# A change to a kernel

A Trainium2 kernel in raw Bass. Each change is traced through the code before it is run; then its result is given, and at the end why.

## The inputs

The reference program's inputs, by name, type and shape:

~~~text
x: float32 [16, 128, 128]
ctx_1024: float32 [16, 128, 128]
L0_xattn_igate_w: float32 [8, 384]
L0_xattn_igate_b: float32 [8]
L0_xattn_fgate_w: float32 [8, 384]
L0_xattn_fgate_b: float32 [8]
L0_xattn_ln_scale: float32 [128]
L0_ffn_k0: bool [256, 512]
L0_ffn_k1: bool [512, 512]
L0_ffn_k2: bool [512, 128]
L0_ffn_s0: float32 []
L0_ffn_s1: float32 []
L0_ffn_s2: float32 []
~~~

## The kernel

This version passes the check below.

~~~python
from contextlib import ExitStack
import concourse.bass as bass
from concourse import mybir
F32 = mybir.dt.float32
F16 = mybir.dt.float16
U8 = mybir.dt.uint8
ALU = mybir.AluOpType
ACT = mybir.ActivationFunctionType
B, S, D = 16, 128, 128
NH = 8
DH = D // NH
GB = 4
NG = B // GB
FFN_LAG = GB + 2
SLOTS = B + FFN_LAG + 1
F = 512
FT = F // 128
VW = 32
ONE = DH
TOK = GB * S
LN_EPS = 1e-5
EPS = 1e-6
LOWEST = -3.0e38
NEVER = 1e30
QK_SCALE = 1.0 / DH ** 0.5
X2_SCALE = 2.0 ** 12
W0_SCALE = 2.0 ** -4
W1_SCALE = 2.0 ** -9
OUT_SCALE = 8.0 / (X2_SCALE * W0_SCALE * W1_SCALE)
def ffn_of_slot(n):
    f, r = divmod(n - FFN_LAG, GB)
    early, late = (([(f - 1, 8)], [(f, 0), (f, 1)]), ([(f, 2), (f, 3)], [(f, 4)]),
                   ([(f, 5)], [(f, 6)]), ([(f, 7)], []))[r]
    return tuple([(i, m) for i, m in part if 0 <= i < NG] for part in (early, late))
def xattn_ffn(nc, x, ctx_in, igate_w, igate_b, fgate_w, fgate_b, ln_scale, k0, k1, k2, s0, s1, s2, running_max, out):
    with ExitStack() as stack:
        def sb(name, shape, dt=F32):
            return stack.enter_context(nc.sbuf_tensor(name, shape, dt))
        def ps(name, shape, dt=F32):
            return stack.enter_context(nc.psum_tensor(name, shape, dt))
        def sem(name):
            return stack.enter_context(nc.semaphore(name))
        ident = sb("ident", [128, 128])
        ident16 = sb("ident16", [128, 128], F16)
        gate_rows = sb("gate_rows", [2 * NH, 3 * D])
        wq = sb("wq", [128, 2, VW])
        wkv = sb("wkv", [128, 2, VW])
        gate_b = sb("gate_b", [128, 2])
        lns = sb("lns", [128, D])
        minus_half = sb("minus_half", [128, 1])
        s_in = sb("s_in", [128, 3])
        s_work = sb("s_work", [128, 8])
        k0_in = sb("k0_in", [128, 2, F], U8)
        k1_in = sb("k1_in", [128, FT, F], U8)
        k2_in = sb("k2_in", [128, FT, D], U8)
        w0 = sb("w0", [128, F], F16)
        w1 = sb("w1", [128, FT, F], F16)
        w2 = sb("w2", [128, FT, D], F16)
        xs = sb("xs", [128, B, D])
        cs_in = sb("cs_in", [128, B, D])
        vals = sb("vals", [128, 2, GB, NH, VW])
        xn = sb("xn", [128, 2 * GB, D])
        st_q = sb("st_q", [128, 2, 6])
        mv_q = sb("mv_q", [128, 2, 2])
        ve_q = sb("ve_q", [128, 2])
        rs_q = sb("rs_q", [128, 2])
        qcT = sb("qcT", [128, 2, GB, 2, S])
        q_heads = sb("q_heads", [128, 2, GB, NH, S])
        f_min = sb("f_min", [128, S])
        f_abs = sb("f_abs", [128, S])
        f_exp = sb("f_exp", [128, S])
        f_ln = sb("f_ln", [128, S])
        cumf = sb("cumf", [128, S])
        a_row = sb("a_row", [128, S])
        max_row = sb("max_row", [128, 2, S])
        m_row = sb("m_row", [128, S])
        aT = sb("aT", [128, 2, GB, VW])
        em = sb("em", [128, 2, GB, VW])
        maxb = sb("maxb", [128, 2, GB, NH, S])
        dmat = sb("dmat", [128, 2, NH, S])
        cmat = sb("cmat", [128, 2, NH, S])
        oT = sb("oT", [128, 2, 2, S])
        den = sb("den", [128, 2, NH])
        hatt = sb("hatt", [128, 2, D])
        st_h = sb("st_h", [128, 2, 6])
        mv_h = sb("mv_h", [128, 2, 2])
        ve_h = sb("ve_h", [128, 2])
        rs_h = sb("rs_h", [128, 2])
        hsc = sb("hsc", [128, 2, D])
        x1 = sb("x1", [128, 3, GB, D])
        st_x = sb("st_x", [128, 2, 6])
        mv_x = sb("mv_x", [128, 2, 2])
        ve_x = sb("ve_x", [128, 2])
        rs_x = sb("rs_x", [128, 2])
        x2 = sb("x2", [128, 2, D])
        x2p = sb("x2p", [128, 2, 2, D], F16)
        x2T = sb("x2T", [128, 2, TOK], F16)
        h1 = sb("h1", [128, FT, 2, TOK], F16)
        h2 = sb("h2", [128, FT, 2, TOK], F16)
        outb = sb("outb", [128, 2, GB, D])
        pT = ps("pT", [128, 2, 2, S])
        pG = ps("pG", [128, 4, S])
        pS = ps("pS", [128, NH, S])
        pO = ps("pO", [128, 4, S])
        pX = ps("pX", [128, 2, TOK], F16)
        pF = [ps(f"pF{i}", [128, TOK], F32) for i in range(2)]
        ctx_loaded = [sem(f"ctx_loaded{g}") for g in range(NG)]
        x_loaded = [sem(f"x_loaded{g}") for g in range(NG)]
        gatew_loaded = sem("gatew_loaded")
        gateb_loaded = sem("gateb_loaded")
        ffnw_loaded = sem("ffnw_loaded")
        lns_loaded = sem("lns_loaded")
        consts_ready = sem("consts_ready")
        q_heads_cleared = sem("q_heads_cleared")
        cleared = sem("cleared")
        gatew_turned = sem("gatew_turned")
        gatew_ready = sem("gatew_ready")
        ffnw_ready = sem("ffnw_ready")
        q_stats = sem("q_stats")
        q_rstd = sem("q_rstd")
        xn_ready = sem("xn_ready")
        vals_ready = sem("vals_ready")
        turned = sem("turned")
        turned_out = sem("turned_out")
        gates_ready = sem("gates_ready")
        f_min_ready = sem("f_min_ready")
        f_ln_ready = sem("f_ln_ready")
        max_ready = sem("max_ready")
        m_ready = sem("m_ready")
        am_turned = sem("am_turned")
        am_ready = sem("am_ready")
        max_stored = sem("max_stored")
        max_spread = [[sem(f"max_spread{p}{j}") for j in range(GB)] for p in range(2)]
        heads_spread = [sem(f"heads_spread{p}") for p in range(2)]
        scores_ready = sem("scores_ready")
        exp_ready = sem("exp_ready")
        masked = sem("masked")
        c_ready = sem("c_ready")
        pv_ready = sem("pv_ready")
        oT_ready = sem("oT_ready")
        o_turned = sem("o_turned")
        o_read = sem("o_read")
        h_stats = sem("h_stats")
        h_rstd = sem("h_rstd")
        x_stats = sem("x_stats")
        x_rstd = sem("x_rstd")
        x1_ready = sem("x1_ready")
        x2_ready = sem("x2_ready")
        x2_high = sem("x2_high")
        x2_low = sem("x2_low")
        x2_turned = sem("x2_turned")
        x2T_ready = sem("x2T_ready")
        ffn_sums = sem("ffn_sums")
        ffn_high = sem("ffn_high")
        ffn_low = sem("ffn_low")
        out_ready = sem("out_ready")
        out_stored = [sem(f"out_stored{p}") for p in range(2)]
        dve_own = sem("dve_own")
        act_own = sem("act_own")
        pool_own = sem("pool_own")
        def group_rows(dram, g):
            return dram[GB * g:GB * (g + 1)].rearrange("b s d -> s b d")
        def store(sp, g):
            sp.wait_ge(out_ready, g + 1)
            sp.dma_start(group_rows(out, g), outb[:, g % 2]).then_inc(out_stored[g % 2], 16)
        block = stack.enter_context(nc.Block())
        @block.sync
        def _(sp):
            def load(g):
                sp.dma_start(xs[:, GB * g:GB * (g + 1)], group_rows(x, g)).then_inc(x_loaded[g], 16)
                if g:
                    sp.dma_start(cs_in[:, GB * g:GB * (g + 1)], group_rows(ctx_in, g)).then_inc(ctx_loaded[g], 16)
            load(0)
            sp.wait_ge(cleared, 1)
            for j in range(GB):
                for n, bias in enumerate((igate_b, fgate_b)):
                    sp.dma_start(gate_b[32 * j:32 * j + NH, n:n + 1],
                                 bias.rearrange("(h a) -> h a", a=1)).then_inc(gateb_loaded, 16)
            load(1)
            for k_dram, k_in in ((k0, k0_in), (k1, k1_in), (k2, k2_in)):
                sp.dma_start(k_in[:, :, :], k_dram.rearrange("(c p) n -> p c n", p=128)).then_inc(ffnw_loaded, 16)
            def spread_heads(g):
                if g == 0:
                    sp.wait_ge(q_heads_cleared, 1)
                if g >= 2:
                    sp.wait_ge(scores_ready, 2 * GB * (g - 1))
                sp.wait_ge(turned_out, GB // 2 * (g + 1))
                for h in range(NH):
                    sp.dma_start(q_heads[DH * h:DH * (h + 1), g % 2, :, h],
                                 qcT[DH * h:DH * (h + 1), g % 2, :, 0]).then_inc(heads_spread[g % 2], 16)
            for g in range(NG):
                spread_heads(g)
                p = g % 2
                sp.wait_ge(max_ready, g + 1)
                for j in range(GB):
                    sp.dma_start(running_max[g, j], max_row[32 * j:32 * j + NH, p, :]).then_inc(max_stored, 16)
                sp.wait_ge(max_stored, 16 * GB * (g + 1))
                if g >= 2:
                    sp.wait_ge(exp_ready, GB * (g - 1))
                for j in range(GB):
                    sp.dma_start(maxb[:, p, j],
                                 running_max[g:g + 1, j].broadcast_to([128, NH, S])).then_inc(max_spread[p][j], 16)
                if g == 0:
                    load(2)
                    load(3)
            for g in range(NG):
                store(sp, g)
            for p in range(2):
                sp.wait_ge(out_stored[p], 16 * (NG // 2))
        @block.tensor
        def _(pe):
            def turn(pair):
                n = 2 * pair
                g = n // GB
                if n % GB == 0:
                    pe.wait_ge(ctx_loaded[g], 16)
                pe.wait_ge(xn_ready, n + 2)
                if pair >= 1:
                    pe.wait_ge(turned_out, pair)
                for i in range(2):
                    pe.transpose(pT[:, i, 0], xn[:, (n + i) % (2 * GB)], ident[:, :])
                    last = pe.transpose(pT[:, i, 1], cs_in[:, n + i], ident[:, :])
                last.then_inc(turned, 1)
            def gates(g):
                if g == 0:
                    pe.wait_ge(gatew_ready, 1)
                else:
                    pe.wait_ge(am_ready, g)
                pe.wait_ge(turned_out, GB // 2 * (g + 1))
                for n in range(2):
                    for part, w in enumerate((wq, wkv)):
                        for j in range(GB):
                            last = pe.matmul(pG[32 * j:32 * j + VW, n], w[:, n, :], qcT[:, g % 2, j, part],
                                             start=(part == 0), stop=(part == 1))
                last.then_inc(gates_ready, 1)
            def turn_am(g):
                pe.wait_ge(m_ready, g + 1)
                pe.transpose(pG[:, 2], a_row[:, :], ident[:, :])
                pe.transpose(pG[:, 3], m_row[:, :], ident[:, :]).then_inc(am_turned, 1)
            def scores(n):
                g, j = divmod(n, GB)
                if j == 0:
                    pe.wait_ge(heads_spread[g % 2], 16 * NH * (g // 2 + 1))
                for half in range(2):
                    if n >= 1:
                        pe.wait_ge(c_ready, 2 * (n - 1) + half + 1)
                    pe.matmul(pS[:, 4 * half:4 * half + 4].rearrange("p h s -> p (h s)"), qcT[:, g % 2, j, 1],
                              q_heads[:, g % 2, j, 4 * half:4 * half + 4].rearrange("p h s -> p (h s)"),
                              start=True, stop=True).then_inc(scores_ready, 1)
            def weigh(n):
                pe.wait_ge(vals_ready, n + 1)
                if n >= 1:
                    pe.wait_ge(o_read, n)
                for half in range(2):
                    pe.wait_ge(c_ready, 2 * n + half + 1)
                    for i in range(4):
                        h = 4 * half + i
                        last = pe.matmul(pO[32 * i:32 * i + VW, half], vals[:, n // GB % 2, n % GB, h],
                                         cmat[:, n % 2, h], start=True, stop=True)
                last.then_inc(pv_ready, 1)
            def turn_o(n):
                pe.wait_ge(oT_ready, n + 1)
                for half in range(2):
                    last = pe.transpose(pO[:, 2 + half], oT[:, n % 2, half], ident[:, :])
                last.then_inc(o_turned, 1)
            def turn_x2(n):
                g, j = divmod(n, GB)
                if j == 0 and g >= 1:
                    pe.wait_ge(x2T_ready, g)
                pe.wait_ge(x2_high, n + 1)
                pe.wait_ge(x2_low, n + 1)
                for part in range(2):
                    last = pe.transpose(pX[:, part, S * j:S * (j + 1)], x2p[:, n % 2, part], ident16[:, :])
                last.then_inc(x2_turned, 1)
            def ffn(f, m):
                if m == 2 * FT:
                    pe.wait_ge(ffn_low, 2 * FT * (f + 1))
                elif m >= 2:
                    pe.wait_ge(ffn_low, 2 * FT * f + m - 1)
                elif f >= 1 and m == 0:
                    pe.wait_ge(ffn_low, 2 * FT * f - 1)
                elif f >= 1:
                    pe.wait_ge(out_ready, f)
                bank = pF[m % 2][:, :]
                if m < FT:
                    if m == 0:
                        pe.wait_ge(ffnw_ready, 1)
                        pe.wait_ge(x2T_ready, f + 1)
                    for part in range(2):
                        last = pe.matmul(bank, w0[:, 128 * m:128 * (m + 1)], x2T[:, part],
                                         start=(part == 0), stop=(part == 1))
                elif m < 2 * FT:
                    for k in range(FT):
                        pe.wait_ge(ffn_low, 2 * FT * f + k + 1)
                        for part in range(2):
                            last = pe.matmul(bank, w1[:, k, 128 * (m - FT):128 * (m - FT + 1)], h1[:, k, part],
                                             start=(k == 0 and part == 0), stop=(k == FT - 1 and part == 1))
                else:
                    for j in range(GB):
                        for k in range(FT):
                            for part in range(2):
                                last = pe.matmul(pF[1][:, D * j:D * (j + 1)], h2[:, k, part, S * j:S * (j + 1)],
                                                 w2[:, k], start=(k == 0 and part == 0),
                                                 stop=(k == FT - 1 and part == 1))
                last.then_inc(ffn_sums, 1)
            pe.wait_ge(consts_ready, 1)
            pe.wait_ge(gatew_loaded, 32)
            for part in range(3):
                last = pe.transpose(pG[:, part, 0:2 * NH], gate_rows[:, D * part:D * (part + 1)],
                                    ident[0:2 * NH, 0:2 * NH])
            last.then_inc(gatew_turned, 1)
            turn(0)
            turn(1)
            gates(0)
            turn_am(0)
            for n in range(SLOTS):
                g, k = divmod(n, GB)
                prepare = n < B and g + 1 < NG
                if n < B:
                    scores(n)
                if 0 <= n - 1 < B:
                    weigh(n - 1)
                if 0 <= n - 3 < B:
                    turn_x2(n - 3)
                if prepare and k == 0:
                    turn(2 * (g + 1))
                if prepare and k == 1:
                    gates(g + 1)
                early, late = ffn_of_slot(n)
                for f, m in early[:1]:
                    ffn(f, m)
                if 0 <= n - 1 < B:
                    turn_o(n - 1)
                if prepare and k == 2:
                    turn_am(g + 1)
                for f, m in early[1:] + late:
                    ffn(f, m)
                if prepare and k == 0:
                    turn(2 * (g + 1) + 1)
        @block.scalar
        def _(act):
            own = [0]
            def step(ins):
                own[0] += 1
                ins.then_inc(act_own, 1)
                act.wait_ge(act_own, own[0])
            def turn_out(pair):
                g, j = divmod(2 * pair, GB)
                act.wait_ge(turned, pair + 1)
                if j == 0 and g >= 2:
                    act.wait_ge(scores_ready, 2 * GB * (g - 1))
                act.copy(qcT[:, g % 2, j:j + 2], pT[:, :]).then_inc(turned_out, 1)
            def gate_logs(g):
                act.wait_ge(f_min_ready, g + 1)
                step(act.activation(f_abs[:, :], pG[:, 1], ACT.Abs, bias=gate_b[:, 1:2]))
                step(act.activation(f_exp[:, :], f_abs[:, :], ACT.Exp, scale=-1.0))
                act.activation(f_ln[:, :], f_exp[:, :], ACT.Ln, bias=1.0).then_inc(f_ln_ready, 1)
            def gate_out(g):
                act.wait_ge(am_turned, g + 1)
                if g >= 2:
                    act.wait_ge(o_read, GB * (g - 1))
                act.copy(aT[:, g % 2].rearrange("p j h -> p (j h)"), pG[:, 2])
                e = em[:, g % 2].rearrange("p j h -> p (j h)")
                step(act.activation(e, pG[:, 3], ACT.Exp, scale=-1.0))
                act.activation(e, e, ACT.Copy, bias=EPS).then_inc(am_ready, 1)
            def decay(n, heads):
                if n >= B:
                    return
                g, j = divmod(n, GB)
                if heads[0] == 0:
                    act.wait_ge(am_ready, g + 1)
                    act.wait_ge(masked, n + 1)
                    if n >= 2:
                        act.wait_ge(c_ready, 2 * (n - 1))
                for h in heads:
                    last = act.activation(dmat[:, n % 2, h], maxb[:, g % 2, j, h], ACT.Exp,
                                          bias=aT[:, g % 2, j, h:h + 1], scale=-1.0)
                if heads[-1] == NH - 1:
                    last.then_inc(exp_ready, 1)
            def take_o(n):
                act.wait_ge(pv_ready, n + 1)
                if n >= 2:
                    act.wait_ge(o_turned, n - 1)
                act.copy(oT[:, n % 2], pO[:, 0:2]).then_inc(oT_ready, 1)
            def x2_take_high(n):
                act.wait_ge(x2_ready, n + 1)
                if n >= 2:
                    act.wait_ge(x2_turned, n - 1)
                act.copy(x2p[:, n % 2, 0], x2[:, n % 2]).then_inc(x2_high, 1)
            def high(f, m):
                if m == 2 * FT:
                    return
                act.wait_ge(ffn_sums, (2 * FT + 1) * f + m + 1)
                dst = h1 if m < FT else h2
                if m == 0 and f >= 1:
                    act.wait_ge(ffn_sums, (2 * FT + 1) * f)
                act.activation(dst[:, m % FT, 0], pF[m % 2][:, :], ACT.Relu).then_inc(ffn_high, 1)
            act.preload_act_table_set("natural_log_exp_and_others")
            act.dma_start(cs_in[:, 0:GB], group_rows(ctx_in, 0)).then_inc(ctx_loaded[0], 16)
            act.dma_start(gate_rows[0:NH, :], igate_w).then_inc(gatew_loaded, 16)
            act.dma_start(gate_rows[NH:2 * NH, :], fgate_w).then_inc(gatew_loaded, 16)
            act.dma_start(lns[:, :], ln_scale.rearrange("(a d) -> a d", a=1).broadcast_to([128, D])).then_inc(lns_loaded, 16)
            for i, s in enumerate((s0, s1, s2)):
                act.dma_start(s_in[:, i:i + 1], s.rearrange("(a d) -> a d", a=1).broadcast_to([128, 1])).then_inc(ffnw_loaded, 16)
            act.wait_ge(consts_ready, 1)
            turn_out(0)
            turn_out(1)
            act.wait_ge(gateb_loaded, 16 * 2 * GB)
            gate_logs(0)
            gate_out(0)
            decay(0, range(NH))
            for n in range(SLOTS):
                g, k = divmod(n, GB)
                prepare = n < B and g + 1 < NG
                for f, m in ffn_of_slot(n - 1)[1]:
                    high(f, m)
                decay(n + 1, range(0, 3))
                if 0 <= n - 1 < B:
                    take_o(n - 1)
                if 0 <= n - 2 < B:
                    x2_take_high(n - 2)
                if prepare and k == 0:
                    turn_out(2 * (g + 1))
                if prepare and k == 1:
                    gate_logs(g + 1)
                decay(n + 1, range(3, 6))
                if prepare and k == 2:
                    gate_out(g + 1)
                for f, m in ffn_of_slot(n)[0]:
                    high(f, m)
                decay(n + 1, range(6, NH))
                if prepare and k == 0:
                    turn_out(2 * (g + 1) + 1)
        @block.vector
        def _(dve):
            own = [0]
            def mark(ins):
                own[0] += 1
                ins.then_inc(dve_own, 1)
                return own[0]
            def step(ins):
                dve.wait_ge(dve_own, mark(ins))
            def q_statistics(n):
                if n >= B:
                    return None
                if n % GB == 0:
                    dve.wait_ge(x_loaded[n // GB], 16)
                return mark(dve.bn_stats(st_q[:, n % 2], xs[:, n]))
            def q_moments(n, stats):
                if n >= B:
                    return
                dve.wait_ge(dve_own, stats)
                if n >= 2:
                    dve.wait_ge(q_rstd, n - 1)
                dve.bn_aggr(mv_q[:, n % 2], st_q[:, n % 2]).then_inc(q_stats, 1)
            def norm_q(n):
                if n >= B:
                    return
                dve.wait_ge(q_rstd, n + 1)
                dve.wait_ge(q_stats, n + 1)
                if n >= 2 * GB and n % 2 == 0:
                    dve.wait_ge(turned, (n - 2 * GB) // 2 + 1)
                dve.tensor_scalar(xn[:, n % (2 * GB)], xs[:, n], mv_q[:, n % 2, 0:1], rs_q[:, n % 2:n % 2 + 1],
                                  ALU.subtract, ALU.mult).then_inc(xn_ready, 1)
            def forget_min(g):
                dve.wait_ge(gates_ready, g + 1)
                if g == 0:
                    dve.wait_ge(gateb_loaded, 16 * 2 * GB)
                dve.tensor_scalar(f_min[:, :], pG[:, 1], gate_b[:, 1:2], 0.0, ALU.add, ALU.min).then_inc(f_min_ready, 1)
            def gate_scans(g):
                dve.wait_ge(f_ln_ready, g + 1)
                dve.wait_ge(f_min_ready, g + 1)
                step(dve.tensor_tensor_scan(cumf[:, :], f_min[:, :], f_ln[:, :], 0.0, ALU.add, ALU.subtract))
                if g >= 1:
                    dve.wait_ge(am_turned, g)
                step(dve.scalar_tensor_tensor(out=a_row[:, :], in0=pG[:, 0], scalar=gate_b[:, 0:1], in1=cumf[:, :],
                                              op0=ALU.add, op1=ALU.subtract))
                if g >= 2:
                    dve.wait_ge(max_stored, 16 * GB * (g - 1))
                dve.tensor_tensor_scan(max_row[:, g % 2], a_row[:, :], a_row[:, :], LOWEST,
                                       ALU.max, ALU.max).then_inc(max_ready, 1)
                dve.wait_ge(max_ready, g + 1)
                dve.tensor_tensor(m_row[:, :], cumf[:, :], max_row[:, g % 2], ALU.add).then_inc(m_ready, 1)
            def make_c(n):
                dve.wait_ge(exp_ready, n + 1)
                if n >= 2:
                    dve.wait_ge(pv_ready, n - 1)
                for half in range(2):
                    part = slice(4 * half, 4 * half + 4)
                    dve.wait_ge(scores_ready, 2 * n + half + 1)
                    dve.scalar_tensor_tensor(out=cmat[:, n % 2, part].rearrange("p h s -> p (h s)"),
                                             in0=pS[:, part].rearrange("p h s -> p (h s)"), scalar=QK_SCALE,
                                             in1=dmat[:, n % 2, part].rearrange("p h s -> p (h s)"),
                                             op0=ALU.mult, op1=ALU.mult).then_inc(c_ready, 1)
            def by_head(n):
                return pO[:, 2:4].rearrange("p a (i v) -> p (a i) v", v=VW)
            def normalizer_1(n):
                dve.wait_ge(o_turned, n + 1)
                dve.wait_ge(am_ready, n // GB + 1)
                return mark(dve.scalar_tensor_tensor(out=den[:, n % 2], in0=by_head(n)[:, :, ONE], scalar=EPS,
                                                     in1=em[:, n // GB % 2, n % GB, 0:NH],
                                                     op0=ALU.subtract, op1=ALU.max, reverse0=True))
            def normalizer_2(n, before):
                dve.wait_ge(dve_own, before)
                return mark(dve.scalar_tensor_tensor(out=den[:, n % 2], in0=by_head(n)[:, :, ONE], scalar=EPS,
                                                     in1=den[:, n % 2], op0=ALU.add, op1=ALU.max))
            def normalizer_3(n, before):
                dve.wait_ge(dve_own, before)
                return mark(dve.reciprocal(den[:, n % 2], den[:, n % 2]))
            def head_out(n, before):
                dve.wait_ge(dve_own, before)
                dve.tensor_tensor(hatt[:, n % 2].rearrange("p (h d) -> p h d", d=DH), by_head(n)[:, :, 0:DH],
                                  den[:, n % 2].unsqueeze(2).broadcast_to([128, NH, DH]), ALU.mult).then_inc(o_read, 1)
            def h_statistics(n):
                dve.wait_ge(o_read, n + 1)
                return mark(dve.bn_stats(st_h[:, n % 2], hatt[:, n % 2]))
            def h_moments(n, before):
                dve.wait_ge(dve_own, before)
                dve.bn_aggr(mv_h[:, n % 2], st_h[:, n % 2]).then_inc(h_stats, 1)
            def h_centred(n):
                if n == 0:
                    dve.wait_ge(lns_loaded, 16)
                dve.wait_ge(h_stats, n + 1)
                return mark(dve.scalar_tensor_tensor(out=hsc[:, n % 2], in0=hatt[:, n % 2], scalar=mv_h[:, n % 2, 0:1],
                                                     in1=lns[:, :], op0=ALU.subtract, op1=ALU.mult))
            def residual(n, before):
                g, j = divmod(n, GB)
                if j == 0 and g >= 3:
                    dve.wait_ge(out_ready, g - 2)
                dve.wait_ge(dve_own, before)
                dve.wait_ge(h_rstd, n + 1)
                dve.scalar_tensor_tensor(out=x1[:, g % 3, j], in0=hsc[:, n % 2], scalar=rs_h[:, n % 2:n % 2 + 1],
                                         in1=xs[:, n], op0=ALU.mult, op1=ALU.add).then_inc(x1_ready, 1)
            def x_statistics(n):
                dve.wait_ge(x1_ready, n + 1)
                return mark(dve.bn_stats(st_x[:, n % 2], x1[:, n // GB % 3, n % GB]))
            def x_moments(n, before):
                dve.wait_ge(dve_own, before)
                dve.bn_aggr(mv_x[:, n % 2], st_x[:, n % 2]).then_inc(x_stats, 1)
            def norm_x(n):
                e = n % 2
                dve.wait_ge(x_rstd, n + 1)
                dve.wait_ge(x_stats, n + 1)
                if n >= 2:
                    dve.wait_ge(x2_low, n - 1)
                dve.tensor_scalar(x2[:, e], x1[:, n // GB % 3, n % GB], mv_x[:, e, 0:1], rs_x[:, e:e + 1],
                                  ALU.subtract, ALU.mult).then_inc(x2_ready, 1)
            def take_x2T(g):
                dve.wait_ge(x2_turned, GB * (g + 1))
                if g >= 1:
                    dve.wait_ge(ffn_sums, (2 * FT + 1) * (g - 1) + FT)
                dve.tensor_copy(x2T[:, :, :], pX[:, :, :]).then_inc(x2T_ready, 1)
            def low(f, m):
                if m == 2 * FT:
                    dve.wait_ge(ffn_sums, (2 * FT + 1) * (f + 1))
                    if f >= 2:
                        dve.wait_ge(out_stored[f % 2], 16 * (f // 2))
                    dve.scalar_tensor_tensor(out=outb[:, f % 2].rearrange("p j d -> p (j d)"), in0=pF[1][:, :],
                                             scalar=s_work[:, 7:8], in1=x1[:, f % 3].rearrange("p j d -> p (j d)"),
                                             op0=ALU.mult, op1=ALU.add).then_inc(out_ready, 1)
                    return
                dve.wait_ge(ffn_high, 2 * FT * f + m + 1)
                dst = h1 if m < FT else h2
                dve.scalar_tensor_tensor(out=dst[:, m % FT, 1], in0=pF[m % 2][:, :], scalar=0.0, in1=dst[:, m % FT, 0],
                                         op0=ALU.max, op1=ALU.subtract).then_inc(ffn_low, 1)
            def ffn_weights():
                dve.wait_ge(ffnw_loaded, 16 * 6)
                step(dve.tensor_scalar(s_work[:, 0:2], s_in[:, 0:2], 0.0, 2.0, ALU.is_ge, ALU.mult))
                step(dve.tensor_scalar(s_work[:, 0:2], s_work[:, 0:2], 1.0, None, ALU.subtract))
                step(dve.tensor_tensor(s_work[:, 2:4], s_work[:, 0:2], s_in[:, 0:2], ALU.mult))
                step(dve.tensor_scalar(s_work[:, 4:5], s_work[:, 0:1], W0_SCALE, None, ALU.mult))
                step(dve.tensor_scalar(s_work[:, 5:6], s_work[:, 1:2], 2.0 * W1_SCALE, None, ALU.mult))
                step(dve.tensor_scalar(s_work[:, 6:7], s_work[:, 1:2], W1_SCALE, None, ALU.mult))
                step(dve.tensor_tensor(s_work[:, 7:8], s_work[:, 2:3], s_work[:, 3:4], ALU.mult))
                step(dve.tensor_tensor(s_work[:, 7:8], s_work[:, 7:8], s_in[:, 2:3], ALU.mult))
                step(dve.tensor_scalar(s_work[:, 7:8], s_work[:, 7:8], OUT_SCALE, None, ALU.mult))
                step(dve.tensor_tensor(w0[:, :], k0_in[:, 0], k0_in[:, 1], ALU.subtract))
                step(dve.tensor_scalar(w0[:, :], w0[:, :], s_work[:, 4:5], None, ALU.mult))
                step(dve.tensor_scalar(w1[:, :, :], k1_in[:, :, :], s_work[:, 5:6], s_work[:, 6:7],
                                       ALU.mult, ALU.subtract))
                dve.tensor_scalar(w2[:, :, :], k2_in[:, :, :], 2.0, 1.0, ALU.mult, ALU.subtract).then_inc(ffnw_ready, 1)
            def gate_cols(part):
                return pG[:, part, 0:2 * NH].rearrange("p (n h) -> p n h", n=2)
            step(dve.memset(gate_b[:, :], 0.0))
            step(dve.memset(wq[:, :, :], 0.0))
            dve.memset(wkv[:, :, :], 0.0).then_inc(cleared, 1)
            dve.wait_ge(cleared, 1)
            dve.wait_ge(gatew_turned, 1)
            step(dve.tensor_copy(wq[:, :, 0:NH], gate_cols(0)))
            step(dve.tensor_copy(wkv[:, :, 0:NH], gate_cols(1)))
            dve.tensor_tensor(wkv[:, :, 0:NH], gate_cols(2), wkv[:, :, 0:NH], ALU.add).then_inc(gatew_ready, 1)
            q_moments(0, q_statistics(0))
            for n in range(1, GB):
                q_moments(n, q_statistics(n))
                norm_q(n - 1)
            norm_q(GB - 1)
            forget_min(0)
            gate_scans(0)
            for n in range(GB, 2 * GB):
                q_moments(n, q_statistics(n))
                if n > GB:
                    norm_q(n - 1)
            ffn_weights()
            for n in range(SLOTS):
                g, k = divmod(n, GB)
                prepare = n < B and g + 1 < NG
                before = ffn_of_slot(n - 1)[1]
                early, late = ffn_of_slot(n)
                behind = 0 <= n - 1 < B
                if n < B:
                    make_c(n)
                for f, m in before:
                    low(f, m)
                if 0 <= n - 2 < B:
                    norm_x(n - 2)
                if (n - FFN_LAG) % GB == 0 and 0 <= (n - FFN_LAG) // GB < NG:
                    take_x2T((n - FFN_LAG) // GB)
                if prepare and k == 1:
                    forget_min(g + 1)
                q_at = q_statistics(n + 2 * GB)
                if behind:
                    at = normalizer_1(n - 1)
                norm_q(n + 2 * GB - 1)
                if behind:
                    at = normalizer_2(n - 1, at)
                q_moments(n + 2 * GB, q_at)
                if behind:
                    at = normalizer_3(n - 1, at)
                    head_out(n - 1, at)
                for f, m in early[:1]:
                    low(f, m)
                if behind:
                    at = h_statistics(n - 1)
                    h_moments(n - 1, at)
                    at = h_centred(n - 1)
                for f, m in early[1:]:
                    low(f, m)
                if behind:
                    residual(n - 1, at)
                    at = x_statistics(n - 1)
                    x_moments(n - 1, at)
                if prepare and k == 1:
                    gate_scans(g + 1)
        @block.gpsimd
        def _(pool):
            own = [0]
            def step(ins):
                own[0] += 1
                ins.then_inc(pool_own, 1)
                pool.wait_ge(pool_own, own[0])
            def rstd(dst, var, work, scale):
                step(pool.tensor_scalar(work, var, LN_EPS, scale, ALU.add, ALU.mult))
                return pool.tensor_tensor(dst, work, minus_half[:, :], ALU.pow)
            def q_scale(n):
                if n >= B:
                    return
                e = n % 2
                pool.wait_ge(q_stats, n + 1)
                if n >= 2:
                    pool.wait_ge(xn_ready, n - 1)
                rstd(rs_q[:, e:e + 1], mv_q[:, e, 1:2], ve_q[:, e:e + 1], 1.0).then_inc(q_rstd, 1)
            def take_values(n):
                if n >= B:
                    return
                g, j = divmod(n, GB)
                if j == 0:
                    pool.wait_ge(ctx_loaded[g], 16)
                if n >= 2 * GB:
                    pool.wait_ge(pv_ready, n - 2 * GB + 1)
                pool.tensor_copy(vals[:, g % 2, j, :, 0:DH], cs_in[:, n].rearrange("p (h d) -> p h d", d=DH)).then_inc(vals_ready, 1)
            def mask(n):
                if n >= B:
                    return
                g, j = divmod(n, GB)
                pool.wait_ge(max_spread[g % 2][j], 16 * (g // 2 + 1))
                pool.affine_select(out=maxb[:, g % 2, j], in_=maxb[:, g % 2, j], compare_op=ALU.is_ge, fill=NEVER,
                                   base=0, pattern=[[0, NH], [1, S]], channel_multiplier=-1).then_inc(masked, 1)
            def h_scale(n):
                e = n % 2
                pool.wait_ge(h_stats, n + 1)
                if n >= 2:
                    pool.wait_ge(x1_ready, n - 1)
                rstd(rs_h[:, e:e + 1], mv_h[:, e, 1:2], ve_h[:, e:e + 1], 1.0).then_inc(h_rstd, 1)
            def x_scale(n):
                e = n % 2
                pool.wait_ge(x_stats, n + 1)
                if n >= 2:
                    pool.wait_ge(x2_ready, n - 1)
                rstd(rs_x[:, e:e + 1], mv_x[:, e, 1:2], ve_x[:, e:e + 1], X2_SCALE ** -2).then_inc(x_rstd, 1)
            def x2_take_low(n):
                pool.wait_ge(x2_high, n + 1)
                pool.tensor_tensor(x2p[:, n % 2, 1], x2[:, n % 2], x2p[:, n % 2, 0], ALU.subtract).then_inc(x2_low, 1)
            step(pool.memset(minus_half[:, :], -0.5))
            step(pool.memset(ident[:, :], 0.0))
            step(pool.affine_select(out=ident[:, :], in_=ident[:, :], compare_op=ALU.not_equal, fill=1.0, base=0,
                                    pattern=[[-1, 128]], channel_multiplier=1))
            step(pool.tensor_copy(ident16[:, :], ident[:, :]))
            step(pool.memset(vals[:, :, :, :, DH:VW], 0.0))
            pool.memset(vals[:, :, :, :, ONE:ONE + 1], 1.0).then_inc(consts_ready, 1)
            pool.memset(q_heads[:, :, :, :, :], 0.0).then_inc(q_heads_cleared, 1)
            pool.wait_ge(consts_ready, 1)
            for n in range(GB):
                q_scale(n)
            for n in range(GB):
                take_values(n)
            for n in range(GB, 2 * GB):
                q_scale(n)
            mask(0)
            mask(1)
            for n in range(SLOTS):
                k = n % GB
                if k < 2:
                    mask(n + 2)
                elif k == 3:
                    mask(n + 1)
                q_scale(n + 2 * GB)
                if 0 <= n - 2 < B:
                    x2_take_low(n - 2)
                if 0 <= n - 1 < B:
                    h_scale(n - 1)
                    x_scale(n - 1)
                if k == 3:
                    mask(n + 2)
                take_values(n + GB)
_INS = ['x', 'ctx_1024', 'L0_xattn_igate_w', 'L0_xattn_igate_b', 'L0_xattn_fgate_w', 'L0_xattn_fgate_b',
        'L0_xattn_ln_scale', 'L0_ffn_k0', 'L0_ffn_k1', 'L0_ffn_k2', 'L0_ffn_s0', 'L0_ffn_s1', 'L0_ffn_s2']
def kernel(**inputs):
    import numpy as np
    import concourse.bacc as bacc
    from concourse.bass_utils import run_bass_kernel_spmd
    nc = bacc.Bacc("TRN2", target_bir_lowering=False, num_devices=1)
    arrays, args = {}, []
    for name in _INS:
        a = np.ascontiguousarray(inputs[name])
        arrays[f"in_{name}"] = a
        args.append(nc.dram_tensor(f"in_{name}", a.shape, mybir.dt.from_np(a.dtype), kind="ExternalInput").ap())
    running_max = nc.dram_tensor("running_max", [NG, GB, NH, S], F32, kind="Internal").ap()
    out = nc.dram_tensor("out", [B, S, D], F32, kind="ExternalOutput").ap()
    xattn_ffn(nc, *args, running_max, out)
    result = run_bass_kernel_spmd(nc, [arrays], core_ids=[0])
    return result.results[0]["out"]
~~~

## The check

Each version is built for the chip and then run in the instruction-level simulator with its race detector on. The run must end, and the outputs must be finite and agree with the reference within bounds. A version can fail by a data race, a semaphore race, a deadlock, NaN or inf, wrong values, a read of memory that it has not written, or a refusal by the build. The simulator fills memory that was never written with NaN and refuses most reads of bytes that still belong to an earlier tile. The race detector takes semaphore waits and drains, with what follows from them, as order. Queue order serves between TensorE's matmuls and transposes, except in the row-tile case below; on another engine it does not order a compute instruction's write after an earlier compute instruction's read, whatever the distance. It also counts as data races, when nothing orders them, two engines on one PSUM bank and 32-partition quadrant, reads included; two matmuls from different row tiles of one tiling mode into one bank and quadrant; and two Pool instructions in which different Q7 cores both read or both write the same 16 partitions, the cores being counted from each operand's start partition. A wait on an engine's compute instruction covers its earlier compute instructions. Most reads of SBUF or PSUM bytes last written under another tensor's name are refused, padding included.

## Change 1, to the kernel above

~~~diff
--- before.py
+++ after.py
@@ -166,19 +166,21 @@
         block = stack.enter_context(nc.Block())
         @block.sync
         def _(sp):
-            def load(g):
+            def load_x(g):
                 sp.dma_start(xs[:, GB * g:GB * (g + 1)], group_rows(x, g)).then_inc(x_loaded[g], 16)
-                if g:
-                    sp.dma_start(cs_in[:, GB * g:GB * (g + 1)], group_rows(ctx_in, g)).then_inc(ctx_loaded[g], 16)
-            load(0)
+            def load_ctx(g):
+                sp.dma_start(cs_in[:, GB * g:GB * (g + 1)], group_rows(ctx_in, g)).then_inc(ctx_loaded[g], 16)
+            load_x(0)
             sp.wait_ge(cleared, 1)
             for j in range(GB):
                 for n, bias in enumerate((igate_b, fgate_b)):
                     sp.dma_start(gate_b[32 * j:32 * j + NH, n:n + 1],
                                  bias.rearrange("(h a) -> h a", a=1)).then_inc(gateb_loaded, 16)
-            load(1)
+            load_x(1)
+            load_ctx(1)
             for k_dram, k_in in ((k0, k0_in), (k1, k1_in), (k2, k2_in)):
                 sp.dma_start(k_in[:, :, :], k_dram.rearrange("(c p) n -> p c n", p=128)).then_inc(ffnw_loaded, 16)
+            load_x(2)
             def spread_heads(g):
                 if g == 0:
                     sp.wait_ge(q_heads_cleared, 1)
@@ -201,8 +203,9 @@
                     sp.dma_start(maxb[:, p, j],
                                  running_max[g:g + 1, j].broadcast_to([128, NH, S])).then_inc(max_spread[p][j], 16)
                 if g == 0:
-                    load(2)
-                    load(3)
+                    load_ctx(2)
+                    load_x(3)
+                    load_ctx(3)
             for g in range(NG):
                 store(sp, g)
             for p in range(2):
@@ -313,9 +316,12 @@
             turn(1)
             gates(0)
             turn_am(0)
+            turn(2)
+            turn(3)
             for n in range(SLOTS):
                 g, k = divmod(n, GB)
                 prepare = n < B and g + 1 < NG
+                early, late = ffn_of_slot(n)
                 if n < B:
                     scores(n)
                 if 0 <= n - 1 < B:
@@ -323,20 +329,19 @@
                 if 0 <= n - 3 < B:
                     turn_x2(n - 3)
                 if prepare and k == 0:
-                    turn(2 * (g + 1))
-                if prepare and k == 1:
                     gates(g + 1)
-                early, late = ffn_of_slot(n)
                 for f, m in early[:1]:
                     ffn(f, m)
                 if 0 <= n - 1 < B:
                     turn_o(n - 1)
-                if prepare and k == 2:
+                if prepare and k == 1:
                     turn_am(g + 1)
+                if k == 3 and g + 2 < NG:
+                    turn(2 * (g + 2))
                 for f, m in early[1:] + late:
                     ffn(f, m)
-                if prepare and k == 0:
-                    turn(2 * (g + 1) + 1)
+                if k == 3 and g + 2 < NG:
+                    turn(2 * (g + 2) + 1)
         @block.scalar
         def _(act):
             own = [0]
@@ -408,6 +413,8 @@
             act.wait_ge(gateb_loaded, 16 * 2 * GB)
             gate_logs(0)
             gate_out(0)
+            turn_out(2)
+            turn_out(3)
             decay(0, range(NH))
             for n in range(SLOTS):
                 g, k = divmod(n, GB)
@@ -420,17 +427,17 @@
                 if 0 <= n - 2 < B:
                     x2_take_high(n - 2)
                 if prepare and k == 0:
-                    turn_out(2 * (g + 1))
-                if prepare and k == 1:
                     gate_logs(g + 1)
                 decay(n + 1, range(3, 6))
-                if prepare and k == 2:
+                if prepare and k == 1:
                     gate_out(g + 1)
+                if k == 3 and g + 2 < NG:
+                    turn_out(2 * (g + 2))
                 for f, m in ffn_of_slot(n)[0]:
                     high(f, m)
                 decay(n + 1, range(6, NH))
-                if prepare and k == 0:
-                    turn_out(2 * (g + 1) + 1)
+                if k == 3 and g + 2 < NG:
+                    turn_out(2 * (g + 2) + 1)
         @block.vector
         def _(dve):
             own = [0]
@@ -600,7 +607,9 @@
                 q_moments(n, q_statistics(n))
                 if n > GB:
                     norm_q(n - 1)
+            norm_q(2 * GB - 1)
             ffn_weights()
+            q_moments(2 * GB, q_statistics(2 * GB))
             for n in range(SLOTS):
                 g, k = divmod(n, GB)
                 prepare = n < B and g + 1 < NG
@@ -615,15 +624,15 @@
                     norm_x(n - 2)
                 if (n - FFN_LAG) % GB == 0 and 0 <= (n - FFN_LAG) // GB < NG:
                     take_x2T((n - FFN_LAG) // GB)
-                if prepare and k == 1:
+                if prepare and k == 0:
                     forget_min(g + 1)
-                q_at = q_statistics(n + 2 * GB)
+                q_at = q_statistics(n + 2 * GB + 1)
                 if behind:
                     at = normalizer_1(n - 1)
-                norm_q(n + 2 * GB - 1)
+                norm_q(n + 2 * GB)
                 if behind:
                     at = normalizer_2(n - 1, at)
-                q_moments(n + 2 * GB, q_at)
+                q_moments(n + 2 * GB + 1, q_at)
                 if behind:
                     at = normalizer_3(n - 1, at)
                     head_out(n - 1, at)
@@ -639,7 +648,7 @@
                     residual(n - 1, at)
                     at = x_statistics(n - 1)
                     x_moments(n - 1, at)
-                if prepare and k == 1:
+                if prepare and k == 0:
                     gate_scans(g + 1)
         @block.gpsimd
         def _(pool):
@@ -703,24 +712,18 @@
                 q_scale(n)
             for n in range(GB):
                 take_values(n)
-            for n in range(GB, 2 * GB):
+            for n in range(GB, 2 * GB + 1):
                 q_scale(n)
             mask(0)
             mask(1)
             for n in range(SLOTS):
-                k = n % GB
-                if k < 2:
-                    mask(n + 2)
-                elif k == 3:
-                    mask(n + 1)
-                q_scale(n + 2 * GB)
+                q_scale(n + 2 * GB + 1)
                 if 0 <= n - 2 < B:
                     x2_take_low(n - 2)
                 if 0 <= n - 1 < B:
                     h_scale(n - 1)
                     x_scale(n - 1)
-                if k == 3:
-                    mask(n + 2)
+                mask(n + 2)
                 take_values(n + GB)
 _INS = ['x', 'ctx_1024', 'L0_xattn_igate_w', 'L0_xattn_igate_b', 'L0_xattn_fgate_w', 'L0_xattn_fgate_b',
         'L0_xattn_ln_scale', 'L0_ffn_k0', 'L0_ffn_k1', 'L0_ffn_k2', 'L0_ffn_s0', 'L0_ffn_s1', 'L0_ffn_s2']
~~~

### Trace

1. Hunks in order.
- SP: `load` is split into `load_x` and `load_ctx`. `load_x(2)` moves ahead of the group loop; `load_ctx(2)`, `load_x(3)` and `load_ctx(3)` stay after group 0's spread (`xs`, `cs_in`, `x_loaded`, `ctx_loaded`).
- PE: `turn(2)`, `turn(3)` enter the prologue. `gates(g+1)` moves from k=1 to k=0, `turn_am(g+1)` from k=2 to k=1. Group g+2 is turned at k=3 (`pT`, `pG`, `xn`, `turned`).
- ACT: `turn_out`, `gate_logs`, `gate_out` move to match (`qcT`, `f_*`, `aT`, `em`).
- DVE: `norm_q(7)` and batch 8's statistics go ahead of the loop; the loop runs one batch further ahead. `forget_min`/`gate_scans` move to k=0.
- Pool: `q_scale(8)` goes ahead of the loop, then `q_scale(n+9)`; every slot does `mask(n+2)` late.

2. Loads. `q_statistics(8)` waits `x_loaded[2]`, issued before `spread_heads(0)`, so the DVE prologue does not depend on SP's group loop. `q_statistics(12)` runs in slot 3 and waits `x_loaded[3]`; `turn(4)` in slot 3 waits `ctx_loaded[2]`. Both loads follow group 0's spread, which needs only `max_ready` 1 and turned pairs 0 and 1. Each semaphore has one DMA.

3. Is `qcT` overwritten too early? Group 2 writes `qcT[:, 0]` in slot 3, while group 0 is still current. `turn_out(4)` has g=2, j=0 and waits `scores_ready >= 2 * GB * (g - 1)` = 8. Scores give two increments per batch, so 8 means batches 0 to 3 are done, and `scores(3)` is issued at the start of PE slot 3. `gates(0)` precedes those on PE. The head-spreading DMAs read `qcT[..., 0]`; `scores(0)` waited 128 on `heads_spread[0]`, so they are covered too. `turn_out(5)` follows that wait on ACT. For group 3 in slot 7 the wait is 16, batches 0 to 7. That wait carries the move.

4. `pT` is one bank. `turn(pair)` waits `turned_out >= pair`, the reader of the previous pair, and `turn_out` waits `turned >= pair+1`. PE order is pairs 0..3, then 4,5 in slot 3 and 6,7 in slot 7; ACT has the same order.

5. `xn` has eight slots. `norm_q(8)` in slot 0 writes slot 0 and waits `turned >= 1`. `norm_q(14)` in slot 6 waits 4, given by the prologue's `turn(3)`. Batch 16 returns at once. For readers: `turn(4)` needs `xn_ready` 10, reached by `norm_q(9)` in DVE slot 1; `turn(5)` needs 12, from `norm_q(11)` in slot 3. Before that DVE needs `scores(3)` and `turn_o(2)`, both ahead of `turn(4)` on PE, and the lows of (f,0),(f,1), whose highs open ACT slot 3. No cycle.

6. Statistics buffers have two slots, and DVE queue order does not order a write after a read. `bn_stats(8)` overwrites `st_q[0]`, read by `bn_aggr(6)`: the wait in `q_moments(7)` on `stats(7)` covers it, as do the `step` waits in `ffn_weights`. `bn_aggr(8)` overwrites `mv_q[0]`, read by `norm_q(6)` and by Pool. Its `dve_own` wait on `bn_stats(8)` covers the first; `q_rstd >= 7` covers Pool's `q_scale(6)`. In slot n, `q_moments(n+9)` overwrites what `norm_q(n+7)` read in slot n-1, and its own mark is later than that read. Pool's `q_scale(n+9)` waits `xn_ready` n+8, so `norm_q(n+7)` has read `rs_q`.

7. Prologue cycle between Pool and DVE? `q_scale(8)` waits `q_stats` 9, reached after `ffn_weights`. DVE up to there needs loads, `gatew_turned` 1, `gates_ready` 1, `f_ln_ready` 1 and `q_rstd` 8, none of which needs `mask(0)`. ACT's `turn_out(3)` needs `norm_q(7)`, which precedes `ffn_weights`. `decay(0)` then waits for `mask(0)`. This delays the start and blocks nothing permanently.

8. `pG` at the new places. `gates(g+1)` waits `am_ready >= g+1`, so `gate_out(g)` has read parts 2 and 3. Before it, `m_ready` released `turn_am(g)`, so DVE had finished part 0, and `gate_logs(g)` precedes `gate_out(g)` on ACT. Within a group: gates, DVE `forget_min`, ACT after `f_min_ready`, DVE after `f_ln_ready`, PE after `m_ready`, ACT after `am_turned`. Only one engine touches that bank at a time. The other condition, `turned_out` 2(g+2), is met by ACT slot 4g-1 or the prologue.

9. Does the earlier gate chain lock? Slot 4: PE runs `scores(4)`, `weigh(3)`, `turn_x2(1)`, `gates(2)`; its operands come from DVE, ACT and Pool slot 3 or earlier, and from SP's `spread_heads(1)`. ACT reaches `gate_logs(2)` after `x2_take_high(2)`, released by `norm_x(2)`, which stands before `forget_min(2)`. `gate_scans(2)` ends DVE slot 4, waiting `f_ln_ready` 3 and `max_stored` 64, from SP's group 0. PE slot 5 does `turn_am(2)`, ACT slot 5 `gate_out(2)`. In slot 9, `ffn(0,7)` precedes `turn_am(3)` and needs lows through 0..5, done in DVE slot 8. No wait points forward.

10. `gate_out(2)` in slot 5 waits `o_read` 4, given by `head_out(3)` in DVE slot 4; slot 9 waits 8, given in slot 8. This protects `em` from DVE, and `aT` through exp, C and weighing. `a_row` and `m_row` wait `am_turned`; `cumf` and `f_min` are covered by the wait on the later `f_min_ready`.

11. Masks. `decay(n+1)` in ACT slot n needs `mask(n+1)`, issued in Pool slot n-1. `mask(4)` in Pool slot 2 waits group 1's spread, whose `max_ready` 2 comes from DVE slot 0. `mask(8)` in slot 6 needs `max_ready` 3 (slot 4), `turned_out` 6 (slot 3) and `exp_ready` 4. `mask(12)` in slot 10 needs `max_ready` 4 (slot 8) and `exp_ready` 8 (ACT slot 6). Order stays 0,1,2,..., so the counts in `masked` keep their meaning.

12. k=3 on PE: `ffn(f,2)`, `turn_o`, turn, `ffn(f,3)`, `ffn(f,4)`, turn. ACT: `turn_out`, `high(f,2)`, `high(f,3)`, the last decay heads, `turn_out`. `ffn(f,4)` needs `low(f,3)`, whose high follows only the first `turn_out`. The orders agree.

13. Weighing: no new tensor, operand or bank appears, only moves. The riskiest access is ACT's write of group g+2 into `qcT[:, g % 2]` during the last slot of group g; `act.wait_ge(scores_ready, 2 * GB * (g - 1))` closes it. No fault was found, so the forecast is a pass, with a missed wait cycle as the remaining doubt.

Verdict before the run: it passes the check (chance of passing: 90 in 100).

### Result

The version passed the check.

## Why change 1 passed

A near version deadlocked:

~~~text
DeadlockException: Deadlock detected!
simulate(): machine quiescent with 16 timeline(s) still parked — deadlock:
  Core 0: DVE waits for PE, PE waits for DVE.
  Core 0: DVE is stuck at I-1590 (TensorScalarPtr, 
~~~

From that version to this one (the hunks that bear on the fault; 7 others are left out):

~~~diff
--- before.py
+++ after.py
@@ -33,6 +33,4 @@
                    ([(f, 5)], [(f, 6)]), ([(f, 7)], []))[r]
     return tuple([(i, m) for i, m in part if 0 <= i < NG] for part in (early, late))
-def q_next(n):
-    return n + 2 * GB + (n > 1)
 def xattn_ffn(nc, x, ctx_in, igate_w, igate_b, fgate_w, fgate_b, ln_scale, k0, k1, k2, s0, s1, s2, running_max, out):
     with ExitStack() as stack:
@@ -316,4 +317,6 @@
             gates(0)
             turn_am(0)
+            turn(2)
+            turn(3)
             for n in range(SLOTS):
                 g, k = divmod(n, GB)
@@ -327,7 +330,4 @@
                     turn_x2(n - 3)
                 if prepare and k == 0:
-                    if g == 0:
-                        turn(2)
-                        turn(3)
                     gates(g + 1)
                 for f, m in early[:1]:
@@ -609,5 +608,7 @@
                 if n > GB:
                     norm_q(n - 1)
+            norm_q(2 * GB - 1)
             ffn_weights()
+            q_moments(2 * GB, q_statistics(2 * GB))
             for n in range(SLOTS):
                 g, k = divmod(n, GB)
@@ -626,11 +627,11 @@
                 if prepare and k == 0:
                     forget_min(g + 1)
-                q_at = q_statistics(q_next(n))
+                q_at = q_statistics(n + 2 * GB + 1)
                 if behind:
                     at = normalizer_1(n - 1)
-                norm_q(q_next(n) - 1)
+                norm_q(n + 2 * GB)
                 if behind:
                     at = normalizer_2(n - 1, at)
-                q_moments(q_next(n), q_at)
+                q_moments(n + 2 * GB + 1, q_at)
                 if behind:
                     at = normalizer_3(n - 1, at)
~~~

The place most easily broken is slot 0. There PE issues `gates(1)`, whose `turned_out` wait is 2 × 2 = 4, so `turn(3)` must be done. `turn(3)` waits `xn_ready` 2 × 3 + 2 = 8, which `norm_q(7)` gives. In slot 0 DVE stops in `forget_min(1)` for `gates_ready` 2. The code therefore needs `norm_q(7)` ahead of that wait. The added `norm_q(2 * GB - 1)` before `ffn_weights()` puts it there, and `turn(2)`, `turn(3)` follow in PE's prologue.

In the near version the last normalization in the DVE prologue was `norm_q(6)`. Batch 7 came from `norm_q(q_next(n) - 1)` with `q_next(0)` = 8, behind `forget_min(1)`. PE held `turn(3)` before `gates(1)` in slot 0, so PE waited for `norm_q(7)` and DVE for `gates(1)`. The message names those two engines. I-1590, a TensorScalarPtr, is likely the `tensor_scalar` of `forget_min(1)`, since the message is cut off before its operands.

For later groups, `forget_min(g + 1)` in slot 4g needs `norm_q(4g + 7)`. The loop's `norm_q(n + 2 * GB)` issues that in slot 4g − 1. For g = 0 that slot does not exist, which is why the prologue line is needed. The rule, that an engine held at a wait cannot reach its own later producer, comes from the code and the message.

On a chip. No chip run of this version is shown, and a pass in the simulator leaves that open.

The trace in hindsight. The forecast was right. Step 7 came nearest: it notes that `norm_q(7)` "precedes `ffn_weights`". It does not tie this to `forget_min(1)`. Step 9 starts the gate chain at slot 4, so the slot 0 chain `norm_q(7)`, `turn(3)`, `gates(1)`, `forget_min(1)` is never followed as one cycle, and step 13 names `qcT` as the riskiest place.

Step 2 is false: group 0's spread "needs only `max_ready` 1 and turned pairs 0 and 1". It also waits `q_heads_cleared` 1 and `max_stored` 16 × 4 × 1 = 64. Neither depends on the later loads, so its conclusion stands.

Step 5 is false where it makes `turn(5)` in slot 3 depend on "the lows of (f,0),(f,1), whose highs open ACT slot 3". `ffn_of_slot(2)` gives f = -1, which is filtered out, so slot 3 has no FFN work. The statement holds first for slot 7, and "No cycle" stands.

Step 10 is false for `f_min`: `f_min_ready` is raised by the instruction that overwrites `f_min`, so a wait on it cannot protect that write. The `step` on the scan that reads `f_min` in `gate_scans` does. For `cumf` the step is right.

The pass settles, for the simulator, step 13's doubt about "a missed wait cycle".

To carry over. When a consumer stage is moved one slot earlier in a software pipeline, check for the first group that each producer stands before its own engine's wait on that stage's result; the slot that serves later groups may not exist for it.
